# A change to a kernel

A Trainium2 kernel in Tile for eight cores. Each change is traced through the code before it is run; then its result is given, and at the end why.

## The inputs

From the reference program:

~~~python
kernel_name = 'mk_adj_resnorm_d1_adj_r2_4501f5'
~~~

The reference program's inputs, by name, type and shape, before any split over the cores:

~~~text
x: bfloat16 [8192, 128]
adj: bfloat16 [8192, 8192]
L0_gnn_Wq: bfloat16 [128, 128]
L0_gnn_bq: bfloat16 [128]
L0_gnn_Wk: bfloat16 [128, 128]
L0_gnn_bk: bfloat16 [128]
L0_gnn_Wv: bfloat16 [128, 128]
L0_gnn_bv: bfloat16 [128]
L0_gnn_Ws: bfloat16 [128, 128]
L0_gnn_bs: bfloat16 [128]
L0_gnn_Wb: bfloat16 [384, 1]
~~~

## The kernel

This version passes the check below.

~~~python
import math
import concourse.bass as bass
import concourse.tile as tile
from concourse import mybir
BF = mybir.dt.bfloat16
F32 = mybir.dt.float32
ALU = mybir.AluOpType
ACT = mybir.ActivationFunctionType
AX = mybir.AxisListType
N, D, H, C = 8192, 128, 4, 32
R = N // 8
SCALE = 1.0 / math.sqrt(C)
def input_shard_spec():
    return {}
def kernel(tc, ins, outs):
    nc = tc.nc
    out = outs[0]
    pid = nc.partition_id()
    x, adj = ins["x"], ins["adj"]
    x_own = x[:, :].rearrange("(r c) f -> c r f", c=8)[bass.ds(pid, 1)]
    adj_own = adj[:, :].rearrange("(r c) m -> c r m", c=8)[bass.ds(pid, 1)]
    PS = bass.MemoryType.PSUM
    with tc.tile_pool(name="const", bufs=1) as cp, tc.tile_pool(name="work", bufs=3) as wp:
        W = {}
        for k in ("Wq", "Wk", "Wv", "Ws"):
            W[k] = cp.tile([128, 128], BF, name=k)
            nc.scalar.dma_start(out=W[k][:], in_=ins["L0_gnn_" + k][:, :])
        bq = cp.tile([128, 1], BF, name="bq")
        nc.scalar.dma_start(out=bq[:], in_=ins["L0_gnn_bq"][:].rearrange("(p o) -> p o", o=1))
        bv = cp.tile([1, 128], BF, name="bv")
        nc.scalar.dma_start(out=bv[:], in_=ins["L0_gnn_bv"][:].rearrange("(o p) -> o p", o=1))
        bs = cp.tile([1, 128], BF, name="bs")
        nc.scalar.dma_start(out=bs[:], in_=ins["L0_gnn_bs"][:].rearrange("(o p) -> o p", o=1))
        wb = cp.tile([128, 3, 128], BF, name="wb")
        nc.scalar.dma_start(
            out=wb[:], in_=ins["L0_gnn_Wb"][:, :].rearrange("(a f) o -> o a f", a=3).broadcast_to([128, 3, 128])
        )
        xo = cp.tile([128, 8, 128], BF, name="xo")
        nc.scalar.dma_start(out=xo[:], in_=x_own[0].rearrange("(t p) f -> p t f", p=128))
        xT = cp.tile([128, 1, N], BF, name="xT")
        nc.sync.dma_start_transpose(out=xT[:], in_=x[:, :])
        xoT = cp.tile([128, 1, R], BF, name="xoT")
        nc.sync.dma_start_transpose(out=xoT[:], in_=x_own[0])
        ones = cp.tile([1, 128], BF, name="ones")
        nc.vector.memset(ones[:], 1.0)
        ident = cp.tile([128, 128], F32, name="ident")
        iot = cp.tile([128, 128], F32, name="iot")
        nc.gpsimd.iota(iot[:], pattern=[[1, 128]], base=0, channel_multiplier=-1, allow_small_or_imprecise_dtypes=True)
        nc.vector.tensor_scalar(out=ident[:], in0=iot[:], scalar1=0.0, scalar2=None, op0=ALU.is_equal)
        w13 = cp.tile([128, 1, 128], F32, name="w13")
        nc.vector.tensor_tensor(out=w13[:, 0, :], in0=wb[:, 0, :], in1=wb[:, 2, :], op=ALU.add)
        w23 = cp.tile([128, 1, 128], F32, name="w23")
        nc.vector.tensor_tensor(out=w23[:, 0, :], in0=wb[:, 1, :], in1=wb[:, 2, :], op=ALU.subtract)
        kT = cp.tile([128, N], BF, name="kT")
        qT = cp.tile([128, R], BF, name="qT")
        V = cp.tile([128, 64, H, 64], BF, name="V")
        nc.gpsimd.memset(V[:, :, :, 32:64], 1.0)
        outT = cp.tile([128, 2, R], F32, name="outT")
        with tc.tile_pool(name="pre", bufs=3, space=PS) as pp:
            for i in range(R // 512):
                p = pp.tile([128, 512], F32, name="p")
                nc.tensor.matmul(p[:], lhsT=W["Wq"][:], rhs=xoT[:, 0, i * 512 : (i + 1) * 512], start=True, stop=True)
                nc.vector.tensor_scalar(
                    out=qT[:, i * 512 : (i + 1) * 512], in0=p[:], scalar1=bq[:], scalar2=None, op0=ALU.add
                )
            for i in range(N // 512):
                p = pp.tile([128, 512], F32, name="p")
                nc.tensor.matmul(p[:], lhsT=W["Wk"][:], rhs=xT[:, 0, i * 512 : (i + 1) * 512], start=True, stop=True)
                nc.scalar.copy(out=kT[:, i * 512 : (i + 1) * 512], in_=p[:])
                p2 = pp.tile([128, 4, 128], F32, name="p2")
                nc.tensor.matmul(
                    p2[:], lhsT=ones[:], rhs=bv[:].rearrange("p (o f) -> p o f", o=1).broadcast_to([1, 4, 128]), start=True, stop=False
                )
                for j in range(4):
                    b = 4 * i + j
                    nc.tensor.matmul(
                        p2[:, j, :], lhsT=xT[:, 0, b * 128 : (b + 1) * 128], rhs=W["Wv"][:], start=False, stop=j == 3
                    )
                nc.vector.tensor_copy(
                    out=V[:, 4 * i : 4 * i + 4, :, 0:32], in_=p2[:].rearrange("p b (h c) -> p b h c", h=H)
                )
        with tc.tile_pool(name="acc", bufs=1, space=PS) as ap, tc.tile_pool(name="sp", bufs=2, space=PS) as sp, tc.tile_pool(
            name="adjp", bufs=3
        ) as jp, tc.tile_pool(name="ep", bufs=4) as ep:
            acc = [[ap.tile([128, 512], F32, name=f"acc{hp}{hf}") for hf in range(2)] for hp in range(2)]
            for g in range(16):
                at = jp.tile([128, 4, R], BF, name="at")
                nc.sync.dma_start_transpose(out=at[:], in_=adj_own[0][:, g * 512 : (g + 1) * 512])
                mk = jp.tile([128, 4, R], BF, name="mk")
                nc.vector.tensor_scalar(out=mk[:], in0=at[:], scalar1=0.0, scalar2=None, op0=ALU.not_equal)
                for bi in range(4):
                    b = 4 * g + bi
                    for hf in range(2):
                        for hp in range(2):
                            s = sp.tile([128, 2, 512], F32, name="s")
                            for k in range(2):
                                p0 = 32 * (2 * hp + k)
                                nc.tensor.matmul(
                                    s[:, k, :],
                                    lhsT=kT[p0 : p0 + 32, b * 128 : (b + 1) * 128],
                                    rhs=qT[p0 : p0 + 32, hf * 512 : (hf + 1) * 512],
                                    start=True,
                                    stop=True,
                                    tile_position=(p0, 0),
                                )
                            e = ep.tile([128, 2, 512], BF, name="e")
                            nc.scalar.activation(out=e[:], in_=s[:], func=ACT.Exp, scale=SCALE)
                            em = ep.tile([128, 2, 512], BF, name="em")
                            nc.vector.tensor_tensor(
                                out=em[:],
                                in0=e[:],
                                in1=mk[:, bi : bi + 1, hf * 512 : (hf + 1) * 512].broadcast_to([128, 2, 512]),
                                op=ALU.mult,
                            )
                            for k in range(2):
                                nc.tensor.matmul(
                                    acc[hp][hf][64 * k : 64 * k + 64, :],
                                    lhsT=V[:, b, 2 * hp + k, :],
                                    rhs=em[:, k, :],
                                    start=b == 0,
                                    stop=b == 63,
                                    tile_position=(0, 64 * k),
                                )
            for hp in range(2):
                for hf in range(2):
                    eng = nc.vector.tensor_copy if hp else nc.scalar.copy
                    eng(out=outT[:, hp, hf * 512 : (hf + 1) * 512], in_=acc[hp][hf][:])
        with tc.tile_pool(name="fin", bufs=2, space=PS) as fp, tc.tile_pool(name="fs", bufs=1) as fs:
            bsb = fp.tile([128, 8, 128], F32, name="xr_ps", bufs=1)
            for t in range(8):
                nc.tensor.matmul(bsb[:, t, :], lhsT=ones[:], rhs=bs[:], start=True, stop=False)
                nc.tensor.matmul(bsb[:, t, :], lhsT=xoT[:, 0, t * 128 : (t + 1) * 128], rhs=W["Ws"][:], start=False, stop=True)
            xr = fs.tile([128, 8, 128], F32, name="xr")
            nc.scalar.copy(out=xr[:], in_=bsb[:])
            nat = [fp.tile([128, 8, 128], F32, name=f"nat{hp}", bufs=1) for hp in range(2)]
            for t in range(8):
                for hp in range(2):
                    nc.tensor.transpose(out=nat[hp][:, t, :], in_=outT[:, hp, t * 128 : (t + 1) * 128], identity=ident[:])
            den = fs.tile([128, 8, H], F32, name="den")
            o = fs.tile([128, 8, C, H], F32, name="o")
            for hp in range(2):
                d = nat[hp][:].rearrange("p t (k v) -> p t k v", k=2)[:, :, :, 32]
                dz = fs.tile([128, 8, 2], F32, name=f"dz{hp}")
                nc.vector.tensor_scalar(out=dz[:], in0=d, scalar1=0.0, scalar2=None, op0=ALU.is_equal)
                nc.vector.tensor_tensor(out=den[:, :, 2 * hp : 2 * hp + 2], in0=d, in1=dz[:], op=ALU.add)
            rec = fs.tile([128, 8, H], F32, name="rec")
            nc.vector.reciprocal(out=rec[:], in_=den[:])
            for h in range(H):
                hp, k = divmod(h, 2)
                nc.vector.tensor_tensor(
                    out=o[:, :, :, h],
                    in0=nat[hp][:, :, 64 * k : 64 * k + 32],
                    in1=rec[:, :, h : h + 1].broadcast_to([128, 8, C]),
                    op=ALU.mult,
                )
            of = o[:].rearrange("p t c h -> p t (c h)")
            t1 = fs.tile([128, 8, 128], F32, name="t1")
            t2 = fs.tile([128, 8, 128], F32, name="t2")
            nc.vector.tensor_tensor(out=t1[:], in0=of, in1=w13[:].broadcast_to([128, 8, 128]), op=ALU.mult)
            nc.gpsimd.tensor_tensor(out=t2[:], in0=xr[:], in1=w23[:].broadcast_to([128, 8, 128]), op=ALU.mult)
            nc.vector.tensor_tensor(out=t1[:], in0=t1[:], in1=t2[:], op=ALU.add)
            lg = fs.tile([128, 8], F32, name="lg")
            nc.vector.reduce_sum(out=lg[:], in_=t1[:], axis=AX.X)
            beta = fs.tile([128, 8, 1], F32, name="beta")
            nc.scalar.activation(out=beta[:, :, 0], in_=lg[:], func=ACT.Tanh, scale=0.5)
            nc.vector.tensor_scalar(out=beta[:], in0=beta[:], scalar1=0.5, scalar2=0.5, op0=ALU.mult, op1=ALU.add)
            y = fs.tile([128, 8, 128], F32, name="y")
            nc.vector.tensor_tensor(out=y[:], in0=xr[:], in1=of, op=ALU.subtract)
            nc.vector.tensor_tensor(out=y[:], in0=y[:], in1=beta[:].broadcast_to([128, 8, 128]), op=ALU.mult)
            nc.vector.tensor_tensor(out=y[:], in0=y[:], in1=of, op=ALU.add)
            nc.vector.tensor_tensor(out=y[:], in0=y[:], in1=xo[:], op=ALU.add)
            st = fs.tile([128, 8, nc.vector.BN_STATS_DIM], F32, name="st")
            mv = fs.tile([128, 8, nc.vector.BN_AGGR_DIM], F32, name="mv")
            for t in range(8):
                nc.vector.bn_stats(out=st[:, t, :], in_=y[:, t, :])
                nc.vector.bn_aggr(out=mv[:, t, :], in_=st[:, t, :])
            eps = fs.tile([128, 1], F32, name="eps")
            nc.vector.memset(eps[:], 1e-5)
            sd = fs.tile([128, 8], F32, name="sd")
            nc.scalar.activation(out=sd[:], in_=mv[:, :, 1], func=ACT.Sqrt, bias=eps[:])
            rs = fs.tile([128, 8], F32, name="rs")
            nc.vector.reciprocal(out=rs[:], in_=sd[:])
            fin = fs.tile([128, 8, 128], BF, name="fin")
            for t in range(8):
                nc.vector.tensor_scalar(
                    out=fin[:, t, :], in0=y[:, t, :], scalar1=mv[:, t, 0:1], scalar2=rs[:, t : t + 1],
                    op0=ALU.subtract, op1=ALU.mult,
                )
            every = fs.tile([128, 8, 8 * 128], BF, name="every")
            fin2 = fin[:].rearrange("p t f -> p (t f)")
            with tc.collective(replica_groups=[list(range(8))], shared_outs=[every[:]], sems=1) as cc:
                (recv,) = cc.sems
                cc.remote_dma_broadcast_einops(every[:], fin2, remote_sem=recv, repeat="R p f -> S p R f")
                cc.wait_inc(recv, 16, acquire=[every[:]])
            ov = out[:, :].rearrange("(t p r) f -> p r t f", t=8, p=128, r=8)
            for r in range(8):
                eng = nc.sync if r % 2 == 0 else nc.scalar
                eng.dma_start(out=ov[:, r], in_=every[:, r, :].rearrange("p (t f) -> p t f", t=8))
~~~

## The check

Each version is built for the chip and then run in the instruction-level simulator with its race detector on. The run must end, and the outputs must be finite and agree with the reference within bounds. A version can fail by a data race, a semaphore race, a deadlock, NaN or inf, wrong values, a read of memory that it has not written, or a refusal by the build. The simulator fills memory that was never written with NaN and refuses most reads of bytes that still belong to an earlier tile. Tile gives a tile its slot at its first write; tiles of one tag take their slots in the order in which the code first writes them, while other ready work may be reordered; a deadlock over slots is found when the kernel is built.

## Change 1, to the kernel above

~~~diff
--- before.py
+++ after.py
@@ -4,12 +4,22 @@
 from concourse import mybir
 BF = mybir.dt.bfloat16
 F32 = mybir.dt.float32
+I32 = mybir.dt.int32
 ALU = mybir.AluOpType
 ACT = mybir.ActivationFunctionType
 AX = mybir.AxisListType
 N, D, H, C = 8192, 128, 4, 32
 R = N // 8
+RT = 64
 SCALE = 1.0 / math.sqrt(C)
+SAFE = 75.0
+PASSES = [
+    (0, 128, ["D"] * 8),
+    (128, 256, ["D"] * 3 + [(64, 2)] * 5),
+    (384, 256, ["D"] + [(64, 2)] * 2 + [(32, 1)] * 2 + [(64, 4)] * 3),
+    (640, 256, ["D+"] + [(64, 2)] + [(32, 1)] + [(64, 4)] * 5),
+    (896, 128, ["D+"] + [(64, 2)] + [(64, 4)] * 6),
+]
 def input_shard_spec():
     return {}
 def kernel(tc, ins, outs):
@@ -20,15 +30,15 @@
     x_own = x[:, :].rearrange("(r c) f -> c r f", c=8)[bass.ds(pid, 1)]
     adj_own = adj[:, :].rearrange("(r c) m -> c r m", c=8)[bass.ds(pid, 1)]
     PS = bass.MemoryType.PSUM
-    with tc.tile_pool(name="const", bufs=1) as cp, tc.tile_pool(name="work", bufs=3) as wp:
+    with tc.tile_pool(name="const", bufs=1) as cp:
         W = {}
         for k in ("Wq", "Wk", "Wv", "Ws"):
             W[k] = cp.tile([128, 128], BF, name=k)
             nc.scalar.dma_start(out=W[k][:], in_=ins["L0_gnn_" + k][:, :])
         bq = cp.tile([128, 1], BF, name="bq")
         nc.scalar.dma_start(out=bq[:], in_=ins["L0_gnn_bq"][:].rearrange("(p o) -> p o", o=1))
-        bv = cp.tile([1, 128], BF, name="bv")
-        nc.scalar.dma_start(out=bv[:], in_=ins["L0_gnn_bv"][:].rearrange("(o p) -> o p", o=1))
+        bvb = cp.tile([128, 1, 128], BF, name="bvb")
+        nc.scalar.dma_start(out=bvb[:, 0, :], in_=ins["L0_gnn_bv"][:].rearrange("(o p) -> o p", o=1).broadcast_to([128, 128]))
         bs = cp.tile([1, 128], BF, name="bs")
         nc.scalar.dma_start(out=bs[:], in_=ins["L0_gnn_bs"][:].rearrange("(o p) -> o p", o=1))
         wb = cp.tile([128, 3, 128], BF, name="wb")
@@ -37,138 +47,460 @@
         )
         xo = cp.tile([128, 8, 128], BF, name="xo")
         nc.scalar.dma_start(out=xo[:], in_=x_own[0].rearrange("(t p) f -> p t f", p=128))
-        xT = cp.tile([128, 1, N], BF, name="xT")
-        nc.sync.dma_start_transpose(out=xT[:], in_=x[:, :])
         xoT = cp.tile([128, 1, R], BF, name="xoT")
         nc.sync.dma_start_transpose(out=xoT[:], in_=x_own[0])
-        ones = cp.tile([1, 128], BF, name="ones")
-        nc.vector.memset(ones[:], 1.0)
-        ident = cp.tile([128, 128], F32, name="ident")
+        onesr = cp.tile([1, 128], BF, name="onesr")
+        nc.vector.memset(onesr[:], 1.0)
+        onesm = cp.tile([128, 128], BF, name="onesm")
+        nc.vector.memset(onesm[:], 1.0)
         iot = cp.tile([128, 128], F32, name="iot")
         nc.gpsimd.iota(iot[:], pattern=[[1, 128]], base=0, channel_multiplier=-1, allow_small_or_imprecise_dtypes=True)
+        ident = cp.tile([128, 128], F32, name="ident")
         nc.vector.tensor_scalar(out=ident[:], in0=iot[:], scalar1=0.0, scalar2=None, op0=ALU.is_equal)
+        tri = cp.tile([128, 128], BF, name="tri")
+        nc.vector.tensor_scalar(out=tri[:], in0=iot[:], scalar1=0.0, scalar2=None, op0=ALU.is_ge)
+        slots = cp.tile([128, 64, 32], BF, name="slots")
+        nc.gpsimd.iota(slots[:], pattern=[[1, 64], [0, 32]], base=1, channel_multiplier=0, allow_small_or_imprecise_dtypes=True)
         w13 = cp.tile([128, 1, 128], F32, name="w13")
         nc.vector.tensor_tensor(out=w13[:, 0, :], in0=wb[:, 0, :], in1=wb[:, 2, :], op=ALU.add)
         w23 = cp.tile([128, 1, 128], F32, name="w23")
         nc.vector.tensor_tensor(out=w23[:, 0, :], in0=wb[:, 1, :], in1=wb[:, 2, :], op=ALU.subtract)
         kT = cp.tile([128, N], BF, name="kT")
         qT = cp.tile([128, R], BF, name="qT")
-        V = cp.tile([128, 64, H, 64], BF, name="V")
-        nc.gpsimd.memset(V[:, :, :, 32:64], 1.0)
-        outT = cp.tile([128, 2, R], F32, name="outT")
-        with tc.tile_pool(name="pre", bufs=3, space=PS) as pp:
-            for i in range(R // 512):
-                p = pp.tile([128, 512], F32, name="p")
-                nc.tensor.matmul(p[:], lhsT=W["Wq"][:], rhs=xoT[:, 0, i * 512 : (i + 1) * 512], start=True, stop=True)
-                nc.vector.tensor_scalar(
-                    out=qT[:, i * 512 : (i + 1) * 512], in0=p[:], scalar1=bq[:], scalar2=None, op0=ALU.add
-                )
-            for i in range(N // 512):
-                p = pp.tile([128, 512], F32, name="p")
-                nc.tensor.matmul(p[:], lhsT=W["Wk"][:], rhs=xT[:, 0, i * 512 : (i + 1) * 512], start=True, stop=True)
-                nc.scalar.copy(out=kT[:, i * 512 : (i + 1) * 512], in_=p[:])
-                p2 = pp.tile([128, 4, 128], F32, name="p2")
-                nc.tensor.matmul(
-                    p2[:], lhsT=ones[:], rhs=bv[:].rearrange("p (o f) -> p o f", o=1).broadcast_to([1, 4, 128]), start=True, stop=False
-                )
-                for j in range(4):
-                    b = 4 * i + j
-                    nc.tensor.matmul(
-                        p2[:, j, :], lhsT=xT[:, 0, b * 128 : (b + 1) * 128], rhs=W["Wv"][:], start=False, stop=j == 3
-                    )
-                nc.vector.tensor_copy(
-                    out=V[:, 4 * i : 4 * i + 4, :, 0:32], in_=p2[:].rearrange("p b (h c) -> p b h c", h=H)
-                )
-        with tc.tile_pool(name="acc", bufs=1, space=PS) as ap, tc.tile_pool(name="sp", bufs=2, space=PS) as sp, tc.tile_pool(
-            name="adjp", bufs=3
-        ) as jp, tc.tile_pool(name="ep", bufs=4) as ep:
-            acc = [[ap.tile([128, 512], F32, name=f"acc{hp}{hf}") for hf in range(2)] for hp in range(2)]
-            for g in range(16):
-                at = jp.tile([128, 4, R], BF, name="at")
-                nc.sync.dma_start_transpose(out=at[:], in_=adj_own[0][:, g * 512 : (g + 1) * 512])
-                mk = jp.tile([128, 4, R], BF, name="mk")
-                nc.vector.tensor_scalar(out=mk[:], in0=at[:], scalar1=0.0, scalar2=None, op0=ALU.not_equal)
-                for bi in range(4):
-                    b = 4 * g + bi
-                    for hf in range(2):
-                        for hp in range(2):
-                            s = sp.tile([128, 2, 512], F32, name="s")
-                            for k in range(2):
-                                p0 = 32 * (2 * hp + k)
-                                nc.tensor.matmul(
-                                    s[:, k, :],
-                                    lhsT=kT[p0 : p0 + 32, b * 128 : (b + 1) * 128],
-                                    rhs=qT[p0 : p0 + 32, hf * 512 : (hf + 1) * 512],
-                                    start=True,
-                                    stop=True,
-                                    tile_position=(p0, 0),
-                                )
-                            e = ep.tile([128, 2, 512], BF, name="e")
-                            nc.scalar.activation(out=e[:], in_=s[:], func=ACT.Exp, scale=SCALE)
-                            em = ep.tile([128, 2, 512], BF, name="em")
-                            nc.vector.tensor_tensor(
-                                out=em[:],
-                                in0=e[:],
-                                in1=mk[:, bi : bi + 1, hf * 512 : (hf + 1) * 512].broadcast_to([128, 2, 512]),
-                                op=ALU.mult,
-                            )
-                            for k in range(2):
-                                nc.tensor.matmul(
-                                    acc[hp][hf][64 * k : 64 * k + 64, :],
-                                    lhsT=V[:, b, 2 * hp + k, :],
-                                    rhs=em[:, k, :],
-                                    start=b == 0,
-                                    stop=b == 63,
-                                    tile_position=(0, 64 * k),
-                                )
-            for hp in range(2):
-                for hf in range(2):
-                    eng = nc.vector.tensor_copy if hp else nc.scalar.copy
-                    eng(out=outT[:, hp, hf * 512 : (hf + 1) * 512], in_=acc[hp][hf][:])
-        with tc.tile_pool(name="fin", bufs=2, space=PS) as fp, tc.tile_pool(name="fs", bufs=1) as fs:
-            bsb = fp.tile([128, 8, 128], F32, name="xr_ps", bufs=1)
-            for t in range(8):
-                nc.tensor.matmul(bsb[:, t, :], lhsT=ones[:], rhs=bs[:], start=True, stop=False)
-                nc.tensor.matmul(bsb[:, t, :], lhsT=xoT[:, 0, t * 128 : (t + 1) * 128], rhs=W["Ws"][:], start=False, stop=True)
-            xr = fs.tile([128, 8, 128], F32, name="xr")
-            nc.scalar.copy(out=xr[:], in_=bsb[:])
-            nat = [fp.tile([128, 8, 128], F32, name=f"nat{hp}", bufs=1) for hp in range(2)]
-            for t in range(8):
-                for hp in range(2):
-                    nc.tensor.transpose(out=nat[hp][:, t, :], in_=outT[:, hp, t * 128 : (t + 1) * 128], identity=ident[:])
-            den = fs.tile([128, 8, H], F32, name="den")
-            o = fs.tile([128, 8, C, H], F32, name="o")
-            for hp in range(2):
-                d = nat[hp][:].rearrange("p t (k v) -> p t k v", k=2)[:, :, :, 32]
-                dz = fs.tile([128, 8, 2], F32, name=f"dz{hp}")
-                nc.vector.tensor_scalar(out=dz[:], in0=d, scalar1=0.0, scalar2=None, op0=ALU.is_equal)
-                nc.vector.tensor_tensor(out=den[:, :, 2 * hp : 2 * hp + 2], in0=d, in1=dz[:], op=ALU.add)
-            rec = fs.tile([128, 8, H], F32, name="rec")
-            nc.vector.reciprocal(out=rec[:], in_=den[:])
+        V = cp.tile([128, 64, 128], BF, name="V")
+        K = cp.tile([128, 64, 128], BF, name="K")
+        xr = cp.tile([128, 8, 128], F32, name="xr")
+        y = cp.tile([128, 8, 128], F32, name="y")
+        vals = cp.tile([128, 1024], BF, name="vals")
+        lim = cp.tile([128, 1024], BF, name="lim")
+        nc.gpsimd.memset(vals[:], 0.0)
+        nc.gpsimd.memset(lim[:], 0.0)
+        vcol = [0]
+        def epilogue(nat, t0, nt, fs, e2):
+            den = fs.tile([128, nt, 2, 2], F32, name="den")
+            dz = fs.tile([128, nt, 2, 2], F32, name="dz")
+            rec = fs.tile([128, nt, H], F32, name="rec")
+            o = fs.tile([128, nt, C, H], F32, name="o")
+            d = nat.rearrange("p t a (g c) -> p t a g c", g=4)[:, :, :, 2:4, 0]
+            nc.vector.tensor_scalar(out=dz[:], in0=d, scalar1=0.0, scalar2=None, op0=ALU.is_equal)
+            nc.vector.tensor_tensor(out=den[:], in0=d, in1=dz[:], op=ALU.add)
+            nc.vector.reciprocal(out=rec[:], in_=den[:].rearrange("p t a b -> p t (a b)"))
             for h in range(H):
                 hp, k = divmod(h, 2)
                 nc.vector.tensor_tensor(
                     out=o[:, :, :, h],
-                    in0=nat[hp][:, :, 64 * k : 64 * k + 32],
-                    in1=rec[:, :, h : h + 1].broadcast_to([128, 8, C]),
+                    in0=nat[:, :, hp, 32 * k : 32 * k + 32],
+                    in1=rec[:, :, h : h + 1].broadcast_to([128, nt, C]),
                     op=ALU.mult,
                 )
+            nz = fs.tile([128, nt, H], F32, name="nz")
+            e2.tensor_scalar(
+                out=nz[:], in0=dz[:].rearrange("p t a b -> p t (a b)"), scalar1=-1.0, scalar2=1.0, op0=ALU.mult, op1=ALU.add
+            )
             of = o[:].rearrange("p t c h -> p t (c h)")
-            t1 = fs.tile([128, 8, 128], F32, name="t1")
-            t2 = fs.tile([128, 8, 128], F32, name="t2")
-            nc.vector.tensor_tensor(out=t1[:], in0=of, in1=w13[:].broadcast_to([128, 8, 128]), op=ALU.mult)
-            nc.gpsimd.tensor_tensor(out=t2[:], in0=xr[:], in1=w23[:].broadcast_to([128, 8, 128]), op=ALU.mult)
-            nc.vector.tensor_tensor(out=t1[:], in0=t1[:], in1=t2[:], op=ALU.add)
-            lg = fs.tile([128, 8], F32, name="lg")
+            t1 = fs.tile([128, nt, 128], F32, name="t1")
+            t2 = fs.tile([128, nt, 128], F32, name="t2")
+            for t in range(nt):
+                e2.tensor_tensor(
+                    out=t1[:, t, :].rearrange("p (c h) -> p c h", h=H),
+                    in0=bvb[:, 0, :].rearrange("p (h c) -> p c h", h=H),
+                    in1=nz[:, t : t + 1, :].broadcast_to([128, C, H]),
+                    op=ALU.mult,
+                )
+            e2.tensor_tensor(out=of, in0=of, in1=t1[:], op=ALU.add)
+            e2.tensor_tensor(out=t1[:], in0=of, in1=w13[:].broadcast_to([128, nt, 128]), op=ALU.mult)
+            e2.tensor_tensor(out=t2[:], in0=xr[:, t0 : t0 + nt, :], in1=w23[:].broadcast_to([128, nt, 128]), op=ALU.mult)
+            e2.tensor_tensor(out=t1[:], in0=t1[:], in1=t2[:], op=ALU.add)
+            lg = fs.tile([128, nt], F32, name="lg")
             nc.vector.reduce_sum(out=lg[:], in_=t1[:], axis=AX.X)
-            beta = fs.tile([128, 8, 1], F32, name="beta")
+            beta = fs.tile([128, nt, 1], F32, name="beta")
             nc.scalar.activation(out=beta[:, :, 0], in_=lg[:], func=ACT.Tanh, scale=0.5)
-            nc.vector.tensor_scalar(out=beta[:], in0=beta[:], scalar1=0.5, scalar2=0.5, op0=ALU.mult, op1=ALU.add)
-            y = fs.tile([128, 8, 128], F32, name="y")
-            nc.vector.tensor_tensor(out=y[:], in0=xr[:], in1=of, op=ALU.subtract)
-            nc.vector.tensor_tensor(out=y[:], in0=y[:], in1=beta[:].broadcast_to([128, 8, 128]), op=ALU.mult)
-            nc.vector.tensor_tensor(out=y[:], in0=y[:], in1=of, op=ALU.add)
-            nc.vector.tensor_tensor(out=y[:], in0=y[:], in1=xo[:], op=ALU.add)
+            e2.tensor_scalar(out=beta[:], in0=beta[:], scalar1=0.5, scalar2=0.5, op0=ALU.mult, op1=ALU.add)
+            yy = y[:, t0 : t0 + nt, :]
+            e2.tensor_tensor(out=t2[:], in0=xr[:, t0 : t0 + nt, :], in1=of, op=ALU.subtract)
+            e2.tensor_tensor(out=t2[:], in0=t2[:], in1=beta[:].broadcast_to([128, nt, 128]), op=ALU.mult)
+            e2.tensor_tensor(out=t2[:], in0=t2[:], in1=of, op=ALU.add)
+            e2.tensor_tensor(out=yy, in0=t2[:], in1=xo[:, t0 : t0 + nt, :], op=ALU.add)
+        with tc.tile_pool(name="sp", bufs=2, space=PS) as sp, tc.tile_pool(name="kb", bufs=1, space=PS) as kb, tc.tile_pool(
+            name="vb", bufs=1, space=PS
+        ) as vb, tc.tile_pool(name="mb", bufs=1, space=PS) as mb, tc.tile_pool(name="ap", bufs=1, space=PS) as ap, tc.tile_pool(
+            name="adjp", bufs=11
+        ) as jp, tc.tile_pool(name="ep", bufs=4) as ep, tc.tile_pool(name="gp", bufs=2) as gpool, tc.tile_pool(
+            name="fs", bufs=1
+        ) as fs:
+            with tc.tile_pool(name="xp", bufs=1) as xp:
+                xT = xp.tile([128, 1, N], BF, name="xT")
+                for i in range(4):
+                    nc.sync.dma_start_transpose(
+                        out=xT[:, :, i * 2048 : (i + 1) * 2048], in_=x[i * 2048 : (i + 1) * 2048, :]
+                    )
+                for i in range(2):
+                    p = mb.tile([128, 512], F32, name="m")
+                    nc.tensor.matmul(p[:], lhsT=W["Wq"][:], rhs=xoT[:, 0, i * 512 : (i + 1) * 512], start=True, stop=True)
+                    nc.vector.tensor_scalar(
+                        out=qT[:, i * 512 : (i + 1) * 512], in0=p[:], scalar1=bq[:], scalar2=None, op0=ALU.add
+                    )
+                def project(i):
+                    p = kb.tile([128, 512], F32, name="k")
+                    nc.tensor.matmul(p[:], lhsT=W["Wk"][:], rhs=xT[:, 0, i * 512 : (i + 1) * 512], start=True, stop=True)
+                    nc.scalar.copy(out=kT[:, i * 512 : (i + 1) * 512], in_=p[:])
+                    p2 = vb.tile([128, 4, 128], F32, name="v")
+                    for j in range(4):
+                        b = 4 * i + j
+                        nc.tensor.matmul(
+                            p2[:, j, :], lhsT=xT[:, 0, b * 128 : (b + 1) * 128], rhs=W["Wv"][:], start=True, stop=True
+                        )
+                    nc.vector.tensor_copy(out=V[:, 4 * i : 4 * i + 4, :], in_=p2[:])
+                for i in range(16):
+                    project(i)
+                for i in range(4):
+                    nc.sync.dma_start_transpose(
+                        out=K[:, 16 * i : 16 * i + 16, :], in_=kT[:, i * 2048 : (i + 1) * 2048]
+                    )
+                for i in range(2):
+                    p = mb.tile([128, 4, 128], F32, name="m")
+                    for j in range(4):
+                        t = 4 * i + j
+                        nc.tensor.matmul(p[:, j, :], lhsT=onesr[:], rhs=bs[:], start=True, stop=False)
+                        nc.tensor.matmul(
+                            p[:, j, :], lhsT=xoT[:, 0, t * 128 : (t + 1) * 128], rhs=W["Ws"][:], start=False, stop=True
+                        )
+                    nc.scalar.copy(out=xr[:, 4 * i : 4 * i + 4, :], in_=p[:])
+            def load(P, gi):
+                r0, nr, _ = PASSES[P]
+                at = jp.tile([128, 8, 256], BF, name="at")
+                v = at[:].rearrange("p b r -> p (b r)")[:, 0 : 8 * nr].rearrange("p (b r) -> p b r", b=8)
+                nc.sync.dma_start_transpose(out=v, in_=adj_own[0][r0 : r0 + nr, gi * 1024 : (gi + 1) * 1024])
+                return v
+            def dense_mask(at, nb, nr):
+                mk = jp.tile([128, 8, 256], BF, name="mk", bufs=5)
+                v = mk[:].rearrange("p b r -> p (b r)")[:, 0 : 8 * nr].rearrange("p (b r) -> p b r", b=8)
+                nc.vector.tensor_scalar(out=v[:, 0:nb, :], in0=at[:, 0:nb, :], scalar1=0.0, scalar2=None, op0=ALU.not_equal)
+                return v
+            def prep(at, b0, nb, nr, cls):
+                Cs, Ww = cls
+                nk = nr // RT
+                T = nb * nk
+                fi = gpool.tile([128, 32], I32, name="fi")
+                nc.vector.tensor_reduce(
+                    out=fi[:, 0:T].rearrange("p (b k) -> p b k", k=nk),
+                    in_=at[:, b0 : b0 + nb, :].bitcast(I32).rearrange("p b (k w) -> p b k w", k=nk),
+                    axis=AX.X, op=ALU.max, apply_absolute_value=True,
+                )
+                f = gpool.tile([128, 32], BF, name="f")
+                nc.vector.tensor_scalar(out=f[:, 0:T], in0=fi[:, 0:T], scalar1=0, scalar2=None, op0=ALU.not_equal)
+                ps = mb.tile([128, 512], F32, name="m")
+                fw = f[:, 0:T].rearrange("p (w j k) -> p w j k", j=Ww, k=nk)
+                pw = ps[:, 0:T].rearrange("p (w j k) -> p w j k", j=Ww, k=nk)
+                nc.tensor.matmul(ps[:, 0:T], lhsT=tri[:], rhs=f[:, 0:T], start=True, stop=Ww == 1)
+                for j in range(1, Ww):
+                    for i in range(j):
+                        nc.tensor.matmul(
+                            pw[:, :, j, :], lhsT=onesm[:], rhs=fw[:, :, i, :], start=False, stop=j == Ww - 1 and i == j - 1
+                        )
+                c0 = vcol[0]
+                vcol[0] += T
+                assert vcol[0] <= 1024
+                val = vals[:, c0 : c0 + T]
+                nc.gpsimd.memset(lim[:, c0 : c0 + T], float(Cs))
+                nc.vector.tensor_tensor(out=val, in0=ps[:, 0:T], in1=f[:, 0:T], op=ALU.mult)
+                sel = gpool.tile([128, 64, 32], BF, name="sel", bufs=8)
+                sv = sel[:].rearrange("p c t -> p (c t)")[:, 0 : Cs * T].rearrange("p (c t) -> p c t", t=T)
+                nc.vector.tensor_tensor(
+                    out=sv,
+                    in0=slots[:, 0:Cs, 0:T],
+                    in1=val.rearrange("p (o t) -> p o t", o=1).broadcast_to([128, Cs, T]),
+                    op=ALU.is_equal,
+                )
+                return sv
+            def gather_kv(cgs, nk):
+                kp = kb.tile([128, 512], F32, name="k")
+                vp = vb.tile([128, 4, 128], F32, name="v")
+                for ci, (sv, sb, at, ab, gb, cls) in enumerate(cgs):
+                    Cs, Ww = cls
+                    for w in range(128 // Cs):
+                        for j in range(Ww):
+                            bi = w * Ww + j
+                            base = (ci * 128 + w * Cs) * nk
+                            rhs = sv[:, 0:Cs, (sb + bi) * nk : (sb + bi + 1) * nk]
+                            for q in range(4):
+                                nc.tensor.matmul(
+                                    kp[32 * q : 32 * q + 32, base : base + Cs * nk],
+                                    lhsT=K[:, gb + bi, 32 * q : 32 * q + 32],
+                                    rhs=rhs, start=j == 0, stop=j == Ww - 1, tile_position=(0, 32 * q),
+                                )
+                    for k in range(nk):
+                        for j in range(Ww):
+                            for w in range(128 // Cs):
+                                bi = w * Ww + j
+                                for q in range(Cs // 32):
+                                    p0 = w * Cs + 32 * q
+                                    nc.tensor.matmul(
+                                        vp[p0 : p0 + 32, ci * nk + k, :],
+                                        lhsT=sv[:, 32 * q : 32 * q + 32, (sb + bi) * nk + k],
+                                        rhs=V[:, gb + bi, :], start=j == 0, stop=j == Ww - 1, tile_position=(0, p0),
+                                    )
+                ks = gpool.tile([128, 4, 128], BF, name="ks", bufs=4)
+                n = len(cgs)
+                for ci in range(n):
+                    nc.scalar.copy(
+                        out=ks[:, ci * nk : (ci + 1) * nk, :],
+                        in_=kp[:, ci * 128 * nk : (ci + 1) * 128 * nk].rearrange("p (s k) -> p k s", k=nk),
+                    )
+                vs = gpool.tile([128, 4, 128], BF, name="vs", bufs=4)
+                nc.vector.tensor_copy(out=vs[:, 0 : n * nk, :], in_=vp[:, 0 : n * nk, :])
+                return ks, vs
+            def gather_m(sets, nk):
+                mp = mb.tile([128, 512], F32, name="m")
+                msk = ep.tile([128, 512], BF, name="msk", bufs=4)
+                lo, hi = None, None
+                for s, cgs in sets:
+                    for ci, (sv, sb, at, ab, gb, cls) in enumerate(cgs):
+                        Cs, Ww = cls
+                        for k in range(nk):
+                            col = s * 256 + (ci * nk + k) * RT
+                            lo = col if lo is None else lo
+                            hi = col + RT
+                            for j in range(Ww):
+                                for w in range(128 // Cs):
+                                    bi = w * Ww + j
+                                    for q in range(Cs // 32):
+                                        p0 = w * Cs + 32 * q
+                                        nc.tensor.matmul(
+                                            mp[p0 : p0 + 32, col : col + RT],
+                                            lhsT=sv[:, 32 * q : 32 * q + 32, (sb + bi) * nk + k],
+                                            rhs=at[:, ab + bi, k * RT : (k + 1) * RT],
+                                            start=j == 0, stop=j == Ww - 1, tile_position=(0, p0),
+                                        )
+                nc.vector.tensor_scalar(out=msk[:, lo:hi], in0=mp[:, lo:hi], scalar1=0.0, scalar2=None, op0=ALU.not_equal)
+                return msk
+            work = []
+            for P, (r0, nr, classes) in enumerate(PASSES):
+                nk = nr // RT
+                sets = []
+                for gi, cls in enumerate(classes):
+                    if cls == "D" or cls == "D+":
+                        nb = 8 if cls == "D" else 4
+                        step = 256 // nr
+                        for b in range(0, nb, step):
+                            sets.append(("D", gi, b))
+                    cgs = []
+                    if cls == "D+":
+                        cgs = [(gi, 4, 4 * i, (64, 2)) for i in range(1)]
+                    elif cls != "D":
+                        Cs, Ww = cls
+                        per = 128 // Cs * Ww
+                        cgs = [(gi, 0, per * i, cls) for i in range(8 // per)]
+                    for cg in cgs:
+                        if sets and sets[-1][0] == "C" and len(sets[-1][1]) * nk < 4:
+                            sets[-1][1].append(cg)
+                        else:
+                            sets.append(("C", [cg]))
+                ds = [sets[i : i + 2] for i in range(0, len(sets), 2)]
+                for i, d in enumerate(ds):
+                    work.append((P, d, i == 0, i == len(ds) - 1))
+            at_of, mk_of, sel_of = {}, {}, {}
+            seq = []
+            for P, d, _, _ in work:
+                for s in d:
+                    for gi in [s[1]] if s[0] == "D" else [c[0] for c in s[1]]:
+                        if (P, gi) not in seq:
+                            seq.append((P, gi))
+            def get_at(key):
+                if key not in at_of:
+                    at_of[key] = load(*key)
+                return at_of[key]
+            def gps(w):
+                P, d, _, _ = work[w]
+                return [(P, gi) for s in d for gi in ([s[1]] if s[0] == "D" else [c[0] for c in s[1]])]
+            done = [0]
+            def stage_prep(w, ahead):
+                want = max(seq.index(k) for k in gps(min(w, len(work) - 1))) + ahead
+                while done[0] <= want and done[0] < len(seq):
+                    key = seq[done[0]]
+                    done[0] += 1
+                    P, gi = key
+                    _, nr, classes = PASSES[P]
+                    at = get_at(key)
+                    cls = classes[gi]
+                    if cls in ("D", "D+"):
+                        mk_of[key] = dense_mask(at, 8 if cls == "D" else 4, nr)
+                    if cls != "D":
+                        b0, nb, c = (4, 4, (64, 2)) if cls == "D+" else (0, 8, cls)
+                        sel_of[key] = (prep(at, b0, nb, nr, c), b0)
+                for key in seq[done[0] : done[0] + 3]:
+                    get_at(key)
+            state = {}
+            def stage_gather(w):
+                P, d, _, _ = work[w]
+                nk = PASSES[P][1] // RT
+                res, comp = [None, None], []
+                for s, st in enumerate(d):
+                    if st[0] == "C":
+                        cgs = []
+                        for gi, b0, off, cls in st[1]:
+                            sv, sb0 = sel_of[(P, gi)]
+                            cgs.append((sv, b0 + off - sb0, at_of[(P, gi)], b0 + off, gi * 8 + b0 + off, cls))
+                        comp.append((s, cgs))
+                        res[s] = gather_kv(cgs, nk)
+                state[w] = [res, gather_m(comp, nk) if comp else None, {}]
+            def stage_scores(w, hp):
+                P, d, _, _ = work[w]
+                r0, nr, _ = PASSES[P]
+                nk = nr // RT
+                res, msk, ems = state[w]
+                s = sp.tile([128, 2, 512], F32, name="s")
+                wid = 256
+                for si, st in enumerate(d):
+                    if st[0] == "D":
+                        for bi in range(256 // nr):
+                            b = st[1] * 8 + st[2] + bi
+                            for k in range(2):
+                                p0 = 32 * (2 * hp + k)
+                                nc.tensor.matmul(
+                                    s[:, k, si * 256 + bi * nr : si * 256 + (bi + 1) * nr],
+                                    lhsT=kT[p0 : p0 + 32, b * 128 : (b + 1) * 128],
+                                    rhs=qT[p0 : p0 + 32, r0 : r0 + nr],
+                                    start=True, stop=True, tile_position=(p0, 0),
+                                )
+                        wid = si * 256 + 256
+                    else:
+                        ks = res[si][0]
+                        n = len(st[1]) * nk
+                        for c in range(n):
+                            for k in range(2):
+                                p0 = 32 * (2 * hp + k)
+                                q0 = r0 + (c % nk) * RT
+                                nc.tensor.matmul(
+                                    s[:, k, si * 256 + c * RT : si * 256 + (c + 1) * RT],
+                                    lhsT=ks[p0 : p0 + 32, c, :],
+                                    rhs=qT[p0 : p0 + 32, q0 : q0 + RT],
+                                    start=True, stop=True, tile_position=(p0, 0),
+                                )
+                        wid = si * 256 + n * RT
+                e = ep.tile([128, 2, 512], BF, name="e")
+                nc.scalar.activation(out=e[:, :, 0:wid], in_=s[:, :, 0:wid], func=ACT.Exp, scale=SCALE)
+                em = ep.tile([128, 2, 512], BF, name="em")
+                parts = []
+                for si, st in enumerate(d):
+                    c0, c1 = si * 256, min(wid, si * 256 + 256)
+                    if st[0] == "D":
+                        m = mk_of[(P, st[1])].rearrange("p b r -> p (b r)")[:, st[2] * nr : st[2] * nr + 256]
+                        parts.append(("D", st[1], st[2] * nr, c0, c1, m))
+                    else:
+                        parts.append(("C", None, None, c0, c1, msk[:, c0:c1]))
+                if len(parts) == 2 and parts[0][0] == parts[1][0]:
+                    a, b = parts
+                    if a[0] == "C":
+                        parts = [("C", None, None, 0, b[4], msk[:, 0 : b[4]])]
+                    elif a[1] == b[1] and a[2] + 256 == b[2]:
+                        m = mk_of[(P, a[1])].rearrange("p b r -> p (b r)")[:, a[2] : a[2] + 512]
+                        parts = [("D", a[1], a[2], 0, 512, m)]
+                for kind, _, _, c0, c1, m in parts:
+                    eng = nc.vector if kind == "D" else nc.gpsimd
+                    eng.tensor_tensor(
+                        out=em[:, :, c0:c1], in0=e[:, :, c0:c1],
+                        in1=m.rearrange("p (o c) -> p o c", o=1).broadcast_to([128, 2, c1 - c0]), op=ALU.mult,
+                    )
+                ems[hp] = em
+            accs = {}
+            def stage_av(w, hp):
+                P, d, first, last = work[w]
+                r0, nr, _ = PASSES[P]
+                nk = nr // RT
+                res, msk, ems = state[w]
+                if first and hp == 0:
+                    accs[P] = ap.tile([128, 2, 256], F32, name="acc")
+                acc = accs[P]
+                em = ems[hp]
+                for si, st in enumerate(d):
+                    segs = []
+                    if st[0] == "D":
+                        for bi in range(256 // nr):
+                            b = st[1] * 8 + st[2] + bi
+                            segs.append((si * 256 + bi * nr, nr, 0, V[:, b, :], True))
+                    else:
+                        vs = res[si][1]
+                        for ci in range(len(st[1])):
+                            for k in range(nk):
+                                segs.append((si * 256 + (ci * nk + k) * RT, RT, k * RT, vs[:, ci * nk + k, :], False))
+                            segs.append((si * 256 + ci * nr, nr, 0, None, True))
+                    beg = first and si == 0
+                    fin = last and si == len(d) - 1
+                    for gi, (c0, n, a0, v, den) in enumerate(segs):
+                        bg = beg and gi == 0
+                        for k in range(2):
+                            h = 2 * hp + k
+                            if v is not None:
+                                nc.tensor.matmul(
+                                    acc[32 * k : 32 * k + 32, hp, a0 : a0 + n], lhsT=v[:, 32 * h : 32 * h + 32],
+                                    rhs=em[:, k, c0 : c0 + n], start=bg, stop=fin, tile_position=(0, 32 * k),
+                                )
+                        if den:
+                            for k in range(2):
+                                nc.tensor.matmul(
+                                    acc[64 + 32 * k : 96 + 32 * k, hp, a0 : a0 + n], lhsT=onesm[:, 0:32],
+                                    rhs=em[:, k, c0 : c0 + n], start=bg, stop=fin, tile_position=(0, 64 + 32 * k),
+                                )
+                if last and hp == 1:
+                    nt = nr // 128
+                    oT = fs.tile([128, 2, 256], F32, name="oT")
+                    nc.vector.tensor_copy(out=oT[:, :, 0:nr], in_=acc[:, :, 0:nr])
+                    nat = mb.tile([128, 2, 2, 128], F32, name="m")
+                    for t in range(nt):
+                        for a in range(2):
+                            nc.tensor.transpose(
+                                out=nat[:, t, a, :], in_=oT[:, a, t * 128 : (t + 1) * 128], identity=ident[:]
+                            )
+                    epilogue(nat[:, 0:nt], r0 // 128, nt, fs, nc.vector if P == len(PASSES) - 1 else nc.gpsimd)
+            GL = 2
+            for w in range(GL):
+                stage_prep(w, 2)
+                stage_gather(w)
+            nW = len(work)
+            for w in range(nW + 1):
+                stage_prep(w + GL, 2)
+                if w + GL < nW:
+                    stage_gather(w + GL)
+                for hp in range(2):
+                    if w < nW:
+                        stage_scores(w, hp)
+                    if w >= 1:
+                        stage_av(w - 1, hp)
+        with tc.tile_pool(name="gd", bufs=1) as gd, tc.tile_pool(name="gps", bufs=1, space=PS) as gps:
+            km = gd.tile([128, 1], F32, name="km")
+            nc.vector.tensor_reduce(out=km[:], in_=kT[:], axis=AX.X, op=ALU.max, apply_absolute_value=True)
+            qm = gd.tile([128, 1], F32, name="qm")
+            nc.vector.tensor_reduce(out=qm[:], in_=qT[:], axis=AX.X, op=ALU.max, apply_absolute_value=True)
+            qk = gd.tile([128, 4], F32, name="qk")
+            nc.vector.memset(qk[:], 0.0)
+            for h in range(H):
+                nc.vector.tensor_tensor(
+                    out=qk[32 * h : 32 * h + 32, h : h + 1], in0=km[32 * h : 32 * h + 32, :], in1=qm[32 * h : 32 * h + 32, :], op=ALU.mult
+                )
+            ov = gd.tile([128, 1024], BF, name="ov")
+            nc.vector.tensor_tensor(out=ov[:], in0=vals[:], in1=lim[:], op=ALU.is_gt)
+            st4 = gd.tile([128, 8], F32, name="st4")
+            nc.vector.memset(st4[:], 0.0)
+            nc.vector.tensor_copy(out=st4[:, 0:4], in_=qk[:])
+            nc.vector.tensor_reduce(out=st4[:, 4:5], in_=ov[:], axis=AX.X, op=ALU.max)
+            onesf = gd.tile([128, 1], F32, name="onesf")
+            nc.vector.memset(onesf[:], 1.0)
+            bp = gps.tile([1, 8], F32, name="bp")
+            nc.tensor.matmul(bp[:], lhsT=onesf[:], rhs=st4[:], start=True, stop=True)
+            bd = gd.tile([1, 8], F32, name="bd")
+            thr = gd.tile([1, 8], F32, name="thr")
+            nc.vector.memset(thr[:], SAFE / SCALE)
+            nc.vector.memset(thr[:, 4:5], 0.5)
+            nc.vector.tensor_tensor(out=bd[:], in0=bp[:], in1=thr[:], op=ALU.is_le)
+            ok = gd.tile([1, 1], F32, name="ok")
+            nc.vector.tensor_reduce(out=ok[:], in_=bd[:], axis=AX.X, op=ALU.min)
+            oki = gd.tile([1, 1], I32, name="oki")
+            nc.vector.tensor_copy(out=oki[:], in_=ok[:])
+            flag = nc.values_load(oki[0:1, 0:1], min_val=0, max_val=1)
+            with tc.If(flag < 1):
+                exact_rows(tc, nc, adj_own, kT, qT, V, ident, epilogue)
+        with tc.tile_pool(name="fin", bufs=1) as fs:
             st = fs.tile([128, 8, nc.vector.BN_STATS_DIM], F32, name="st")
             mv = fs.tile([128, 8, nc.vector.BN_AGGR_DIM], F32, name="mv")
             for t in range(8):
@@ -196,3 +528,46 @@
             for r in range(8):
                 eng = nc.sync if r % 2 == 0 else nc.scalar
                 eng.dma_start(out=ov[:, r], in_=every[:, r, :].rearrange("p (t f) -> p t f", t=8))
+def exact_rows(tc, nc, adj_own, kT, qT, V, ident, epilogue):
+    PS = bass.MemoryType.PSUM
+    with tc.tile_pool(name="fb", bufs=1) as fb, tc.tile_pool(name="fbp", bufs=2, space=PS) as fp:
+        nat = fb.tile([128, 8, 2, 128], F32, name="natf")
+        with tc.For_i(0, 8, 1) as t:
+            an = fb.tile([128, N], BF, name="an")
+            nc.sync.dma_start(out=an[:], in_=adj_own[0][bass.ds(t * 128, 128), :])
+            neg = fb.tile([128, N], BF, name="neg")
+            nc.vector.tensor_scalar(out=neg[:], in0=an[:], scalar1=0.0, scalar2=-1e30, op0=ALU.is_equal, op1=ALU.mult)
+            nc.vector.tensor_scalar(out=an[:], in0=an[:], scalar1=0.0, scalar2=None, op0=ALU.not_equal)
+            qt = fb.tile([128, 128], BF, name="qt")
+            nc.vector.tensor_copy(out=qt[:], in_=qT[:, bass.ds(t * 128, 128)])
+            for h in range(H):
+                hp, k = divmod(h, 2)
+                sm = fb.tile([128, N], F32, name="sm")
+                for j in range(N // 512):
+                    s = fp.tile([128, 512], F32, name="sf")
+                    nc.tensor.matmul(
+                        s[:], lhsT=qt[32 * h : 32 * h + 32, :], rhs=kT[32 * h : 32 * h + 32, j * 512 : (j + 1) * 512],
+                        start=True, stop=True, tile_position=(32 * h, 0),
+                    )
+                    nc.vector.tensor_tensor(
+                        out=sm[:, j * 512 : (j + 1) * 512], in0=s[:], in1=neg[:, j * 512 : (j + 1) * 512], op=ALU.add
+                    )
+                mx = fb.tile([128, 1], F32, name="mx")
+                nc.vector.tensor_reduce(out=mx[:], in_=sm[:], axis=AX.X, op=ALU.max)
+                nmx = fb.tile([128, 1], F32, name="nmx")
+                nc.vector.tensor_scalar(out=nmx[:], in0=mx[:], scalar1=-1.0, scalar2=None, op0=ALU.mult)
+                nc.vector.tensor_scalar(out=sm[:], in0=sm[:], scalar1=nmx[:], scalar2=None, op0=ALU.add)
+                nc.scalar.activation(out=sm[:], in_=sm[:], func=ACT.Exp, scale=SCALE)
+                nc.vector.tensor_tensor(out=sm[:], in0=sm[:], in1=an[:], op=ALU.mult)
+                acc = fp.tile([128, 32], F32, name="af")
+                for b in range(64):
+                    tp = fp.tile([128, 128], F32, name="tp")
+                    nc.tensor.transpose(out=tp[:], in_=sm[:, b * 128 : (b + 1) * 128], identity=ident[:])
+                    eT = fb.tile([128, 128], BF, name="eT", bufs=2)
+                    nc.scalar.copy(out=eT[:], in_=tp[:])
+                    nc.tensor.matmul(
+                        acc[:], lhsT=eT[:], rhs=V[:, b, 32 * h : 32 * h + 32], start=b == 0, stop=b == 63
+                    )
+                nc.vector.tensor_copy(out=nat[:, bass.ds(t, 1), hp, 32 * k : 32 * k + 32], in_=acc[:].rearrange("p (o c) -> p o c", o=1))
+                nc.vector.tensor_reduce(out=nat[:, bass.ds(t, 1), hp, 64 + 32 * k : 65 + 32 * k], in_=sm[:].rearrange("p (o m) -> p o m", o=1), axis=AX.X, op=ALU.add)
+        epilogue(nat[:], 0, 8, fb, nc.vector)
~~~

### Trace

1. Hunks in order.
- Header: `RT`, `SAFE`, `PASSES` (five row passes; classes dense `D`, half dense `D+`, gathered `(slots, window)`).
- Constants: `bvb` replaces `bv`; `onesr`, `onesm`, `tri`, `slots`, `K`, `xr`, `y`, `vals`, `lim` are new; `V` becomes [128,64,128]. `epilogue` runs per pass with engine `e2`.
- Pools: `sp` 2×2 banks; `kb`, `vb`, `mb`, `ap` one each; SBUF `adjp` 11, `ep` 4, `gp`, `fs`, short-lived `xp`.
- `project`, `load`, `dense_mask`, `prep`, `gather_kv`, `gather_m`: tags `k`, `v`, `m`, `at`, `mk`, `sel`, `ks`, `vs`, `msk`.
- `stage_scores`, `stage_av`: `s`, `e`, `em`, and one `acc` tile [128,2,256] per pass.
- Guard: `flag` and `tc.If` around `exact_rows`. The final norm and broadcast are unchanged.

2. PSUM space. `s` is 4 KiB, so two banks, times two is 4. `k`, `v`, `m` and `acc` (2×256×4 = 2048 bytes) take 1 each: 8 of 8. The guard opens after these pools close: `bp` 1 plus `sf`, `af`, `tp` at two each is 7. This fits.

3. SBUF space, bytes per partition. Constants come to 76,832. `adjp`: 11×4096 + 5×4096 = 65,536. `ep`: 20,480. `gp`: 256+128+32,768+4096+4096 = 41,344. `fs`: about 5,312. Sum 209,504 against about 208 KiB. `xT` adds 16,384 if it must coexist, giving 225,888. The `with tc.tile_pool(name="xp"...)` block ends before the first `at`, `sel`, `e` or `mk` is requested, so the peak is 209,504 if the space of a closed pool goes to later tiles of pools that are already open. How the builder places such pools is not settled by the printed lines; a residual risk of refusal remains.

4. `prep`. `iot` is column minus partition, so `tri[p,j]` is 1 for p ≤ j, an inclusive prefix count. The first matmul covers all T columns with start; the `onesm` matmuls add earlier window blocks to subsets of them. One start precedes all the adds, so no bits are lost. T sums to 160 + 224 + 240 + 120 = 744, below the asserted 1024. Counts above 256 may round in bf16 but still exceed 64. Closed.

5. `gather_kv` and `gather_m`. Question: does a later start in the same bank and quadrant clear bits that an open group needs? In `kp` the order is w, then j, then q: for one base, j=0 starts and j=1 adds before the next w starts. In `vp` the order is k, then j, then w, q; each (w,q) is its own quadrant, so each group closes before the next k. `mp` is the same. Completed data survives a later start, because only bits are cleared. Closed.

6. Slots. In pass 0 each `D` group holds 8 blocks, 2 per set, 2 sets per work item: two work items per group. While scores read group g, `stage_prep(w + GL, 2)` has reached about g+3: 4 live `mk` of 5. `sel` dies at its gather. In the last pass the work items are [D,D], [C,C], [C,C], [C]; the first gather covers groups 0 to 2 with prep to 4 and loads to 7: 8 `at` of 11, 5 `sel` of 8. No cycle.

7. Engines. `nc.gpsimd` runs products on `e`, `msk` and `em`, all SBUF. In `epilogue` the PSUM `nat` is read only by `nc.vector`; `e2` sees SBUF only. `qk` reads `km` and `qm` from the same start quadrant. `gather_m` converts `lo:hi`; for nk=2 only the final C set is short and stands alone, so no unwritten gap is read. Closed.

8. `acc`. The lines are `accs[P] = ap.tile([128, 2, 256], F32, name="acc")`, `bg = beg and gi == 0`, and `acc[32 * k : 32 * k + 32, hp, a0 : a0 + n] ... start=bg`. `hp=0` owns columns 0–255 and `hp=1` columns 256–511 of the same 2 KiB bank. Both use quadrants 0 and 1 for numerators and 2 and 3 for `64 + 32 * k` denominators. `beg` does not mention `hp`, so each `hp` issues a start in all four quadrants. The old code gave each (hp, hf) its own bank. Question: does the second start spoil the first group?

9. Run pass 0 (nr=128). Work 0 holds sets ("D",0,0) and ("D",0,2): blocks 0–3, keys 0–511.
- `stage_av(0, 0)`: block 0 starts on columns 0–127 and blocks 1–3 add. Bits of columns 0–127 are set.
- `stage_av(0, 1)`: block 0 starts on columns 256–383. The Trainium skill's PSUM page states that a start clears the bits, not the data, of the whole bank over the written quadrants, and that a second such start makes the first group's next non-start matmul overwrite its partial sum. The bits of columns 0–127 are now clear.
- `stage_av(1, 0)`: `first` is false, so start is False. Block 4 finds clear bits and overwrites. The sums of blocks 0–3 for heads 0 and 1 vanish, numerator and denominator alike. Later blocks add normally.
- Middle trip: no more starts in this pass, so blocks 4–63 are kept. Last: `oT` copies a heads 0–1 sum lacking keys 0–511; heads 2–3 are complete.

10. Other passes. With nr=256 a set is one block, so work 0 holds blocks 0 and 1 and keys 0–255 are lost. In the last pass `D+` gives two D sets, blocks 0–3, again 512 keys. These are the columns that `PASSES` keeps dense while later ones are gathered into 32 or 64 slots, which suggests that they hold more neighbours per key than the gathered ones. Sparse late rows therefore probably lose a large share of their neighbours. If the `hp=1` start came ahead of the `hp=0` one, heads 2–3 would lose instead.

11. Can it be hidden? Numerator and denominator lose the same terms, so the quotient is a finite average over fewer keys. If nothing remains, `dz` makes the divisor 1. Neither NaN nor inf appears. The guard checks `vals` against `lim` and the |k|·|q| bound; it does not look at `acc`. Only if `flag` were 0 would `exact_rows` recompute `y` and cover the loss, and the class table is evidently chosen so that it is not taken. No access is unordered: the loss lies in PE program order within one bank, which the race detector has no cause to report.

12. `exact_rows`. `acc` there is its own bank per head with one group; `nat` columns 64+32k match the epilogue's 2:4 groups. Nothing found.

13. Weighing. The lost first partial sum of one head pair in every pass is certain on every schedule and gives finite wrong rows. A refusal over SBUF placement is only possible (step 3). Whether every row moves beyond the bound depends on the adjacency, but losing the dense leading keys for two of four heads is far larger than rounding. Wrong values are expected.

Verdict before the run: it gives wrong values (chance of passing: 9 in 100).

### Result

The version was refused by the build.

~~~text
ValueError: Not enough space for pool "xp" with 16 kb per partition, max_allocated=0 in MemoryType.SB. There was 3.25 kb per partition left
Pool allocated at kernel.py:144
~~~

## Trying a fix

Step 3 left this placement open. The message settles it: pool "xp" wants 16 KiB, `xT` of 8192 bf16 values, and 3.25 KiB per partition are left. The new header opens `adjp`, `ep`, `gp` and `fs` before `xp`, and a pool's whole space is taken when it opens, so the later end of `xp` frees nothing in time. A repair has to let `xT` die before those four open. The projection block uses only `const`, `kb`, `vb` and `mb`, so it can stand in its own pools, with the main pools opened before `load`; this keeps every buffer count. The start fault of steps 8 and 9 is mended as well: one zero product starts the whole `acc` bank, and both `hp` groups then only add.

~~~diff
--- before.py
+++ after.py
@@ -54,4 +54,6 @@
         onesm = cp.tile([128, 128], BF, name="onesm")
         nc.vector.memset(onesm[:], 1.0)
+        zrow = cp.tile([1, 128], BF, name="zrow")
+        nc.vector.memset(zrow[:], 0.0)
         iot = cp.tile([128, 128], F32, name="iot")
         nc.gpsimd.iota(iot[:], pattern=[[1, 128]], base=0, channel_multiplier=-1, allow_small_or_imprecise_dtypes=True)
@@ -122,11 +124,7 @@
             e2.tensor_tensor(out=t2[:], in0=t2[:], in1=of, op=ALU.add)
             e2.tensor_tensor(out=yy, in0=t2[:], in1=xo[:, t0 : t0 + nt, :], op=ALU.add)
-        with tc.tile_pool(name="sp", bufs=2, space=PS) as sp, tc.tile_pool(name="kb", bufs=1, space=PS) as kb, tc.tile_pool(
-            name="vb", bufs=1, space=PS
-        ) as vb, tc.tile_pool(name="mb", bufs=1, space=PS) as mb, tc.tile_pool(name="ap", bufs=1, space=PS) as ap, tc.tile_pool(
-            name="adjp", bufs=11
-        ) as jp, tc.tile_pool(name="ep", bufs=4) as ep, tc.tile_pool(name="gp", bufs=2) as gpool, tc.tile_pool(
-            name="fs", bufs=1
-        ) as fs:
+        with tc.tile_pool(name="kb0", bufs=1, space=PS) as kb, tc.tile_pool(
+            name="vb0", bufs=1, space=PS
+        ) as vb, tc.tile_pool(name="mb0", bufs=1, space=PS) as mb:
             with tc.tile_pool(name="xp", bufs=1) as xp:
                 xT = xp.tile([128, 1, N], BF, name="xT")
@@ -167,4 +165,11 @@
                         )
                     nc.scalar.copy(out=xr[:, 4 * i : 4 * i + 4, :], in_=p[:])
+        with tc.tile_pool(name="sp", bufs=2, space=PS) as sp, tc.tile_pool(name="kb", bufs=1, space=PS) as kb, tc.tile_pool(
+            name="vb", bufs=1, space=PS
+        ) as vb, tc.tile_pool(name="mb", bufs=1, space=PS) as mb, tc.tile_pool(name="ap", bufs=1, space=PS) as ap, tc.tile_pool(
+            name="adjp", bufs=11
+        ) as jp, tc.tile_pool(name="ep", bufs=4) as ep, tc.tile_pool(name="gp", bufs=2) as gpool, tc.tile_pool(
+            name="fs", bufs=1
+        ) as fs:
             def load(P, gi):
                 r0, nr, _ = PASSES[P]
@@ -412,4 +417,7 @@
                 if first and hp == 0:
                     accs[P] = ap.tile([128, 2, 256], F32, name="acc")
+                    nc.tensor.matmul(
+                        accs[P][:].rearrange("p a c -> p (a c)"), lhsT=zrow[:], rhs=kT[0:1, 0:512], start=True, stop=False
+                    )
                 acc = accs[P]
                 em = ems[hp]
@@ -426,8 +434,6 @@
                                 segs.append((si * 256 + (ci * nk + k) * RT, RT, k * RT, vs[:, ci * nk + k, :], False))
                             segs.append((si * 256 + ci * nr, nr, 0, None, True))
-                    beg = first and si == 0
                     fin = last and si == len(d) - 1
                     for gi, (c0, n, a0, v, den) in enumerate(segs):
-                        bg = beg and gi == 0
                         for k in range(2):
                             h = 2 * hp + k
@@ -435,5 +441,5 @@
                                 nc.tensor.matmul(
                                     acc[32 * k : 32 * k + 32, hp, a0 : a0 + n], lhsT=v[:, 32 * h : 32 * h + 32],
-                                    rhs=em[:, k, c0 : c0 + n], start=bg, stop=fin, tile_position=(0, 32 * k),
+                                    rhs=em[:, k, c0 : c0 + n], start=False, stop=fin, tile_position=(0, 32 * k),
                                 )
                         if den:
@@ -441,5 +447,5 @@
                                 nc.tensor.matmul(
                                     acc[64 + 32 * k : 96 + 32 * k, hp, a0 : a0 + n], lhsT=onesm[:, 0:32],
-                                    rhs=em[:, k, c0 : c0 + n], start=bg, stop=fin, tile_position=(0, 64 + 32 * k),
+                                    rhs=em[:, k, c0 : c0 + n], start=False, stop=fin, tile_position=(0, 64 + 32 * k),
                                 )
                 if last and hp == 1:
~~~

During projection only the constants and 16 KiB of `xT` are held. Afterwards the main pools need what they had when 3.25 KiB were left, plus 256 bytes for `zrow`. The three early PSUM pools close before the eight banks are taken. The zero product overlaps every later `acc` write and so comes first. Untried code remains behind the refusal: integer reduction, the guard, `exact_rows`, and slot order across work items. Any of these may still fail, so the odds are only moderately good. Chance of passing: 62 in 100.

The patched version stopped with an error in the simulator.

~~~text
concourse.bass_interp.WorkerFailure: Worker process crashed during simulation: 1 (exit code 1), 2 (exit code 1), 3 (exit code 1), 4 (exit code 1), 5 (exit code 1), 6 (exit code 1), 7 (exit code 1), 8 (exit code 1)
Worker 1 raised RuntimeError: I-1343: start=False matmul into acc_435 outside an open accumulation group in that PSUM bank (none started, already stopped, or the data belongs to another group): missing start=True?
(The other workers' errors are in this exception's `raised`, and on stderr.)
~~~

### A second try, on top of the first

The placement fault is gone: the version builds and runs into the simulator. The patch fell short on the group flags, which it changed only at the start. The message refuses I-1343, a `start=False` matmul into `acc_435`, as outside an open group. It prints no source line, so the exact matmul is not certain. The likely case is "already stopped": `fin = last and si == len(d) - 1` sets stop on every matmul of the final set, once for each segment and each `hp`, while all now belong to the one group that the zero product opened. In pass 0 that set has two blocks, so the second block adds in a quadrant that the first has stopped. The group needs one end after all its adds. A second zero product over the whole bank gives it, with every add left at `stop=False`.

~~~diff
--- before.py
+++ after.py
@@ -434,5 +434,4 @@
                                 segs.append((si * 256 + (ci * nk + k) * RT, RT, k * RT, vs[:, ci * nk + k, :], False))
                             segs.append((si * 256 + ci * nr, nr, 0, None, True))
-                    fin = last and si == len(d) - 1
                     for gi, (c0, n, a0, v, den) in enumerate(segs):
                         for k in range(2):
@@ -441,5 +440,5 @@
                                 nc.tensor.matmul(
                                     acc[32 * k : 32 * k + 32, hp, a0 : a0 + n], lhsT=v[:, 32 * h : 32 * h + 32],
-                                    rhs=em[:, k, c0 : c0 + n], start=False, stop=fin, tile_position=(0, 32 * k),
+                                    rhs=em[:, k, c0 : c0 + n], start=False, stop=False, tile_position=(0, 32 * k),
                                 )
                         if den:
@@ -447,7 +446,10 @@
                                 nc.tensor.matmul(
                                     acc[64 + 32 * k : 96 + 32 * k, hp, a0 : a0 + n], lhsT=onesm[:, 0:32],
-                                    rhs=em[:, k, c0 : c0 + n], start=False, stop=fin, tile_position=(0, 64 + 32 * k),
+                                    rhs=em[:, k, c0 : c0 + n], start=False, stop=False, tile_position=(0, 64 + 32 * k),
                                 )
                 if last and hp == 1:
+                    nc.tensor.matmul(
+                        acc[:].rearrange("p a c -> p (a c)"), lhsT=zrow[:], rhs=kT[0:1, 0:512], start=False, stop=True
+                    )
                     nt = nr // 128
                     oT = fs.tile([128, 2, 256], F32, name="oT")
~~~

The closing product covers all 128 partitions and 512 columns, so it overlaps every add and comes before the copy to `oT`. It adds zero, and it ends the group whether groups are followed by bank or by quadrant. No space is added. If the refusal was instead about adds in column tiles under a full-height start, the error returns. The gathered passes and the guard may also hide something. Chance of passing: 68 in 100.

The patched version passed the check.

The check passes, so the placement is cured along with the group flags; the patched version was not run on a chip. Early `adjp` loads whose space was `xT`'s wait for its last use. The first try said that a repair has to let `xT` die first; by space alone, fewer buffers in the main pools would also have made room for it. The first try ran the opening product without the closing product and the changed stops, and it stopped with an error, so the opening product alone was not enough. The run does not show whether `exact_rows` was taken.

## Why change 1 failed

What decides is nesting: an inner pool needs its room on top of the full size of every pool open around it, as the refusal shows. Before the change `xT` lay in `const` and no inner SBUF pool had to fit beside the gather buffers.

The flags have their own rules. A start clears the written-bits of its bank in the quadrants it writes, by the Trainium skill's PSUM page, so in a bank shared by both `hp` each quadrant needs one start ahead of all its adds, or, as the same page also gives for trn2, a memset to 0 first and no start on any matmul. The second run adds the checker's rule, on the likely reading that the group had been stopped: in a quadrant, no add may follow the stop of its group there. The same page states that `last_mm` has no observable effect on hardware, so an early stop alone would not change a sum there. The old `acc` tiles had a bank for each `hp` and `hf`, and each 64-partition half was stopped once, at block 63.

On a chip. The build refuses this version, so no program exists and nothing reaches a chip.

The trace in hindsight. The forecast was wrong at step 3. Its sums, with and without `xT`, were right to within 160 bytes. It then lowered the peak on the unproved condition "if the space of a closed pool goes to later tiles of pools that are already open", and step 13 ranked a refusal below a runtime fault. By the step's own figures `xp` opens about 13,000 bytes over the limit, and a refusal by the build comes before any wrong value.

The second fault, steps 8 to 10, was not reached in the first run, and later versions no longer had it. The lines and the Trainium skill's PSUM page support it; that the failing lines would give wrong values was not run, and by the second run's message the simulator may stop on a group fault with an error instead. The trace did not ask about stops: `fin` also ends both `hp` groups more than once. The patched version opens each `acc` bank once and closes it once.

To carry over. When a change opens a pool inside other open SBUF pools, add its full size to the full sizes of all of them, even if their tiles are first written after it closes. Rank an excess in that sum ahead of any fault that needs the kernel to run. When several groups that are open at once are merged into one PSUM bank, check both ends in each quadrant: at most one start, before all the adds, and, for the checker on the reading above, no stop before the last of them.
